# A change to a kernel

A Trainium2 kernel in Tile for eight cores. Each change is traced through the code before it is run; then its result is given, and at the end why.

## The inputs

From the reference program:

~~~python
kernel_name = 'mk_macaron_d1_jaxref_r4_2dcbd9'
~~~

The reference program's inputs, by name, type and shape, before any split over the cores:

~~~text
L0_attn_x: bfloat16 [8, 512, 512]
L0_attn_Wq: bfloat16 [512, 1024]
L0_attn_Wk: bfloat16 [512, 256]
L0_attn_Wv: bfloat16 [512, 128]
L0_attn_Wo: bfloat16 [512, 512]
L0_attn_lq1: bfloat16 [16, 32]
L0_attn_lq2: bfloat16 [16, 32]
L0_attn_lk1: bfloat16 [16, 32]
L0_attn_lk2: bfloat16 [16, 32]
L0_attn_rms_w: bfloat16 [32]
L0_ffn_router_w: bfloat16 [512, 16]
L0_ffn_router_b: bfloat16 [16]
L0_ffn_expert_w: bfloat16 [512, 512]
L0_ffn_expert_b: bfloat16 [512]
~~~

## The kernel

This version passes the check below. Parts that the changes do not touch are left out, as marked.

~~~python
import contextlib
import numpy as np
import ml_dtypes
import concourse.tile as tile
import concourse.bass as bass
from concourse import mybir
from concourse.libnrt import PhysicalAddress, get_dma_mask_from_physical, logical_to_physical_core_id
F32 = mybir.dt.float32
F16 = mybir.dt.float16
BF16 = mybir.dt.bfloat16
I32 = mybir.dt.int32
ALU = mybir.AluOpType
ACTF = mybir.ActivationFunctionType
AX = mybir.AxisListType
# ... lines 15 to 21 left out
def _consts():
    p = np.arange(128)
    ident = np.eye(128, dtype=np.float32)
    sel32 = (p[:, None] % 32 == p[None, :] % 32).astype(np.float32)
    m32 = np.where(np.arange(32)[None, :] > (p[:, None] % 32), NEG, 0.0).astype(np.float32)
    ones = np.ones((128, 128), np.float32)
    mk = np.zeros((128, 4, 128), np.float32)
    for jj in range(4):
        mk[:, jj, :] = np.where(p[None, :] > 32 * jj + (p[:, None] % 32), NEG, 0.0)
    cb = np.concatenate([ident, ones, sel32, m32, mk.reshape(128, 512)], axis=1).astype(ml_dtypes.bfloat16)
    theta = (1.0 / 10000.0 ** (np.arange(0, 64, 2, dtype=np.float32) / 64)).astype(np.float32).reshape(2, 1, 16)
    sign = np.array([-1.0, 1.0], np.float32).reshape(1, 2, 1)
    rope = np.zeros((128, 4, 2, 64), np.float32)
    for t in range(4):
        for q in range(128):
            ang = np.float32(128 * t + q) * np.broadcast_to(theta, (2, 2, 16))
            rope[q, t, 0] = np.cos(ang).reshape(-1)
            rope[q, t, 1] = (np.sin(ang) * sign).reshape(-1)
    rope = rope.reshape(128, 512).astype(np.float16)
# ... lines 41 to 43 left out
    k16 = np.arange(16)
    selr = np.zeros((128, 256), np.float32)
    for r2 in range(2):
        for k in range(16):
            R, e = k // 2, k % 2
            selr[k, r2 * 128:(r2 + 1) * 128] = ((e_ == e) & (part * 2 + r2 == R))
    blk = (e_[:, None] == e_[None, :]).astype(np.float32)
    oht = (thr[:, None] == k16[None, :]).astype(np.float32)
    ohe = (e_[:, None] == np.arange(2)[None, :]).astype(np.float32)
    pick = np.zeros((128, 128), np.float32)
    pick[0, :] = 1
    pick[64, :] = 1
    lamsel = np.zeros((128, 128), np.float32)
    lamoh = np.zeros((128, 4), np.float32)
    for h in range(16):
# ... lines 59 to 65 stand in the diff
    for r in range(7):
        ci[:, r] = thr.astype(np.int64) << (26 - 4 * r)
    return cb, rope, cf, cs, ci, c16
def kernel(tc, ins, outs):
# ... lines 70 to 80 left out
    with contextlib.ExitStack() as es:
        P1 = es.enter_context(tc.sbuf_pool(name="persist", bufs=1))
        W = es.enter_context(tc.sbuf_pool(name="work", bufs=2))
        W4 = es.enter_context(tc.sbuf_pool(name="work4", bufs=4))
        PE_ = es.enter_context(tc.psum_pool(name="pse", bufs=4))
        PD = es.enter_context(tc.psum_pool(name="psd", bufs=2))
        PM = es.enter_context(tc.psum_pool(name="psm", bufs=1))
# ... lines 88 to 98 left out
        nc.scalar.activation(warm[:, 1:2], warm[:, 0:1], ACTF.Exp)
        nc.sync.dma_start(out=cb[:, 128:256], in_=cb_d[:, 128:256])
        cf = P1.tile([128, cf_np.shape[1]], F32, name="cf")
        nc.sync.dma_start(out=cf[:], in_=cf_d[:])
# ... lines 103 to 105 left out
        Wkv = P1.tile([128, 4, 400], BF16, name="Wkv")
        nc.sync.dma_start(out=Wkv[:, :, 384:400], in_=ins["L0_ffn_router_w"].rearrange("(c p) n -> p c n", p=128))
        nc.sync.dma_start(out=Wkv[:, :, 0:256], in_=ins["L0_attn_Wk"].rearrange("(c p) n -> p c n", p=128))
# ... lines 109 to 115 stand in the diff
        nc.sync.dma_start(out=be[:], in_=ins["L0_ffn_expert_b"].rearrange("(o n) -> o n", o=1))
        cs = P1.tile([16, 388], F32, name="cs")
        nc.sync.dma_start(out=cs[:], in_=cs_d[:])
        ci = P1.tile([128, 8], I32, name="ci")
        nc.sync.dma_start(out=ci[:], in_=ci_d[:])
        c16 = P1.tile([128, 144], F16, name="c16")
# ... lines 122 to 124 left out
        for i, nm in enumerate(["lq1", "lk1", "lq2", "lk2"]):
# ... lines 126 to 131 left out
            nc.sync.dma_start(out=rmsw[32 * g:32 * g + 32, :], in_=ins["L0_attn_rms_w"].rearrange("(d o) -> d o", o=1))
        ident = cb[:, 0:128]
        ones = cb[:, 128:256]
# ... lines 135 to 146 stand in the diff
        ident16 = c16[:, 16:144]
        state = {}
        def weight_prep():
            csr_ps = PM.tile([128, 16], F32, name="csr_ps", tag="mm")
            for c in range(4):
                nc.tensor.matmul(csr_ps[:], ones, rw[:, c, :], start=(c == 0), stop=(c == 3))
            rb_ps = PM.tile([128, 16], F32, name="rb_ps", tag="mm")
            nc.tensor.matmul(rb_ps[:], ones[0:1, :], rb[:], start=True, stop=True)
# ... lines 155 to 159 left out
        def attn_prep():
            vt = P1.tile([128, 4, 4, 33], BF16, name="vt")
            nc.gpsimd.memset(vt[:], 1.0)
            kz = P1.tile([128, 4, 2, 512], F16, name="kz")
            nc.gpsimd.memset(kz[:], 0.0)
            state.update(kz=kz, vt=vt)
        def lambda_steps():
# ... lines 167 to 171 left out
            yield
            ls = W.tile([16, 2], F32, name="ls")
            nc.vector.tensor_reduce(out=ls[:], in_=lp[:], axis=AX.X, op=ALU.add)
            le = W.tile([16, 2], F32, name="le")
            nc.scalar.activation(le[:], ls[:], ACTF.Exp)
            yield
# ... lines 178 to 190 left out
        def stats(tag):
# ... lines 192 to 195 left out
            rstd = P1.tile([128, 4], F32, name="rstd" + tag)
# ... lines 197 to 210 left out
        class FFN:
# ... lines 212 to 217 left out
            def pre_steps(self, t, l0):
# ... lines 219 to 227 left out
                nc.scalar.activation(ex[:], l2[:], ACTF.Exp, bias=mx[:], scale=1.0, accum_out=sm[:])
                yield
# ... lines 230 to 233 left out
                nc.tensor.transpose(stp, self.Sx[:, t, :], identf)
                yield
                nc.vector.tensor_copy(self.ST[:, t * 128:(t + 1) * 128], stp)
            def normed(self, t):
                nc.gpsimd.tensor_scalar(out=self.xn[:, t, :], in0=self.x[:, t, :], scalar1=self.mv[:, t, 0:1], scalar2=self.rstd[:, t:t + 1], op0=ALU.subtract, op1=ALU.mult)
            def turned(self, t):
                tr(self.xn[:, t, :], self.xT, t)
            def expert(self, t):
                u = PE_.tile([128, 512], F32, name="u", tag="en")
                for c in range(4):
                    nc.tensor.matmul(u[:], self.xT[:, c, t * 128:(t + 1) * 128], We[:, c, :], start=(c == 0), stop=False)
                nc.tensor.matmul(u[:], ones[0:1, :], be[:], start=False, stop=True)
                nc.scalar.mul(self.y[:, t, :], u[:], 0.5)
            def exchange(self):
                self.recv = P1.tile([16, 512], F32, name="recv" + self.tag, tag="recv")
                with tc.collective(replica_groups=RG, shared_outs=[self.recv[:]], sems=1) as cc:
                    (sem,) = cc.sems
                    inc = cc.remote_dma_broadcast_einops(self.recv[:], self.ST[:], remote_sem=sem, rearrange="R (S e) t -> S (R e) t")
                    cc.wait_inc(sem, inc, acquire=[self.recv[:]])
            def select(self, fill=lambda where: None):
                tag, recv = self.tag, self.recv
                vps = [PE_.tile([128, 512], F32, name="vps%d" % i, tag="en")[:] for i in range(2)]
                for r2 in range(2):
                    nc.tensor.matmul(vps[r2], selr[0:16, r2 * 128:(r2 + 1) * 128], recv[:], start=True, stop=True)
                vals_t = P1.tile([128, 1024], F32, name="vals" + tag, tag="vals")
# ... lines 259 to 264 stand in the diff
                bs_i = P1.tile([128, NR], I32, name="bs_i" + tag)
                nc.vector.memset(lo_i[:, 0:1], 0)
# ... lines 267 to 273 stand in the diff
                    tot = PM.tile([128, 16], F32, name="tot", tag="mm")
                    for e in range(2):
                        pe = slice(64 * e, 64 * e + 64)
                        nc.tensor.matmul(tot[pe, :], cnt[pe, 0:1].broadcast_to([64, 64]), c16[pe, 0:16], start=True, stop=True)
                    if r + 1 < NR:
                        nc.vector.tensor_tensor(out=bs_i[:, r:r + 1], in0=lo_i[:, r:r + 1], in1=ci[:, r + 1:r + 2], op=ALU.bitwise_or)
                    fill(r)
# ... lines 281 to 283 left out
                    nc.vector.tensor_scalar(out=j2[:, 1:16], in0=tot[:, 1:16], scalar1=255.5, scalar2=float(2 ** 23 if big else 2 ** (23 - s)),
                                            op0=ALU.is_ge, op1=ALU.add, accum_out=idx[:])
# ... lines 286 to 291 left out
                nc.vector.tensor_scalar(out=tsel[:], in0=ohe, scalar1=lo_i[:, NR:NR + 1].bitcast(F32), scalar2=None, op0=ALU.mult)
                tps = PM.tile([128, 2], F32, name="tps", tag="mm")
                nc.tensor.matmul(tps[:], pick, tsel[:], start=True, stop=True)
# ... lines 295 to 297 left out
                with tc.collective(replica_groups=RG, shared_outs=[tall[:]], sems=1) as cc:
                    (sem,) = cc.sems
                    inc = cc.remote_dma_broadcast_einops(tall[:], tmine[:], remote_sem=sem, repeat="R p f -> S p R f")
                    cc.wait_inc(sem, inc, acquire=[tall[:]])
                fill("wait")
# ... lines 303 to 312 left out
        st, mv, rstd = f1.st, f1.mv, f1.rstd
        xrT = P1.tile([128, 4, 512], BF16, name="xrT", tag="xrT")
        lg = PM.tile([128, 4, 16], F32, name="lg1", tag="at")
        vxe = P1.tile([128, 4], F32, name="vxe")
        stdx = P1.tile([128, 4], F32, name="stdx")
# ... lines 318 to 332 left out
        def keep_warm(n):
            wps = PD.tile([128, 512], F32, name="wps", tag="dT")
            for i in range(n):
                nc.tensor.matmul(wps[:], ident, x_sb[:, i % 4, :], start=True, stop=True)
        keep_warm(7)
        def b16(ap):
            return ap.unsqueeze(2).broadcast_to([128, 4, 16])
        xn = P1.tile([128, 4, 512], BF16, name="xn1", tag="x1a")
        def norm(eng, t):
            eng.tensor_scalar(out=xn[:, t, :], in0=x_sb[:, t, :], scalar1=mv[:, t, 0:1], scalar2=rstd[:, t:t + 1], op0=ALU.subtract, op1=ALU.mult)
        l1 = W.tile([128, 4, 16], F32, name="l1a")
        nc.vector.tensor_tensor(out=l1[:], in0=csr[:].unsqueeze(1).broadcast_to([128, 4, 16]), in1=b16(mv[:, :, 0]), op=ALU.mult)
        nc.vector.tensor_tensor(out=l1[:], in0=lg[:], in1=l1[:], op=ALU.add)
        nc.vector.tensor_tensor(out=l1[:], in0=l1[:], in1=b16(rstd[:]), op=ALU.mult)
        nc.vector.tensor_tensor(out=l1[:], in0=l1[:], in1=rbb[:].unsqueeze(1).broadcast_to([128, 4, 16]), op=ALU.add)
        mx = W.tile([128, 4], F32, name="mx4")
        nc.vector.tensor_reduce(out=mx[:], in_=l1[:], axis=AX.X, op=ALU.max)
        nc.vector.tensor_tensor(out=l1[:], in0=l1[:], in1=b16(mx[:]), op=ALU.subtract)
        nc.scalar.activation(f1.Sx[:], l1[:], ACTF.Exp)
        lgr = P1.tile([128, 4, 16], F32, name="lgr")
        nc.scalar.copy(lgr[:], lg[:])
        norm(nc.vector, 0)
        sm = W.tile([128, 4], F32, name="sm4")
        nc.vector.tensor_reduce(out=sm[:], in_=f1.Sx[:], axis=AX.X, op=ALU.add)
# ... lines 357 to 359 left out
        for t in range(4):
            nc.tensor.transpose(stp[:, t, :], f1.Sx[:, t, :], identf)
        sv = stp[:].rearrange("e t n -> e (t n)")
# ... lines 363 to 369 stand in the diff
        cov = P1.tile([128, 4], F32, name="cov")
        yr = P1.tile([128, 4, 16], F32, name="yr")
        sy = P1.tile([128, 2, 4], F32, name="sy")
        my = P1.tile([128, 4], F32, name="my")
        def tr(src, dst, t):
            tp = PD.tile([128, 4, 128], BF16, name="tpf", tag="dT")
            for c in range(4):
                nc.tensor.transpose(tp[:, c, :], src[:, c * 128:(c + 1) * 128], ident)
            nc.scalar.copy(dst[:, :, t * 128:(t + 1) * 128], tp[:])
        for t in range(1, 4):
            norm(nc.vector, t)
# ... lines 381 to 386 stand in the diff
            T = ycT if part else xnT
            if ci == 0:
                Rs[part, t] = W.tile([128, 20, 64], F16, name="R", bufs=3)
            R = Rs[part, t]
            ps = PE_.tile([128, 512], F32, name="pj", tag="en")
            wn = 400 if ci == 2 else 512
            for c in range(4):
                wt = Wkv[:, c, 0:wn] if ci == 2 else Wq[:, c, 512 * ci:512 * ci + 512]
                nc.tensor.matmul(ps[:, 0:wn], T[:, c, t * 128:(t + 1) * 128], wt, start=(c == 0), stop=(c == 3))
            if ci < 2:
                nc.scalar.copy(R[:, 8 * ci:8 * ci + 8, :].rearrange("p h (a w i) -> p (h a) w i", a=2, w=2),
                               ps[:].rearrange("p (m i w) -> p m w i", i=16, w=2))
            else:
                nc.scalar.mul(R[:, 16:20, :].rearrange("p h (a w i) -> p (h a) w i", a=2, w=2),
                              ps[:, 0:256].rearrange("p (m i w) -> p m w i", i=16, w=2), float(1.0 / np.sqrt(D)))
                nc.scalar.copy(AB[:, part, t, 1280:1408], ps[:, 256:384])
                if part:
                    nc.scalar.copy(yr[:, t, :], ps[:, 384:400])
# ... lines 405 to 410 left out
        def rope1(part, t):
            T1 = W.tile([128, 20, 64], F16, name="T1", bufs=3)
            T2 = W.tile([128, 20, 64], F16, name="T2", bufs=3)
            Ts[part, t] = T1, T2
            nc.vector.tensor_tensor(out=T1[:], in0=Rs[part, t][:], in1=rope[:, t, 0, :].unsqueeze(1).broadcast_to([128, 20, 64]), op=ALU.mult)
        def rope2(part, t):
            R = Rs.pop((part, t))
            T1, T2 = Ts.pop((part, t))
            sin = rope[:, t, 1, :].rearrange("p (a w i) -> p a w i", a=2, w=2)
            for w in range(2):
                nc.vector.tensor_tensor(out=half(T2[:], w), in0=half(R[:], 1 - w), in1=sin[:, :, w, :].unsqueeze(1).broadcast_to([128, 20, 2, 16]), op=ALU.mult)
            eng = nc.vector if (part, t) == (1, 3) else nc.gpsimd
            for a in range(2):
                eng.tensor_tensor(out=AB[:, part, t, 0:1024].rearrange("p (a h g e) -> p a g h e", a=2, h=4, g=4)[:, a], in0=q4(T1[:], a), in1=q4(T2[:], a), op=ALU.add)
            eng.tensor_tensor(out=AB[:, part, t, 1024:1280].rearrange("p (a g e) -> p g a e", a=2, g=4), in0=k4(T1[:]), in1=k4(T2[:]), op=ALU.add)
        def expert1(t):
            u = PD.tile([128, 512], F32, name="u1", tag="dT")
            for c in range(4):
                nc.tensor.matmul(u[:], xnT[:, c, t * 128:(t + 1) * 128], We[:, c, :], start=(c == 0), stop=False)
            nc.tensor.matmul(u[:], ones[0:1, :], be[:], start=False, stop=True)
            nc.scalar.activation(y1[:, t, :], u[:], ACTF.Copy, scale=0.5, accum_out=sy[:, 0, t:t + 1])
            sqj = W.tile([128, 512], BF16, name="sqj")
            nc.scalar.activation(sqj[:], u[:], ACTF.Square, scale=0.5, accum_out=sy[:, 1, t:t + 1])
        def centre(t):
            nc.vector.tensor_scalar(out=my[:, t:t + 1], in0=sy[:, 0, t:t + 1], scalar1=1.0 / 512, scalar2=None, op0=ALU.mult)
# ... lines 436 to 442 stand in the diff
            peq.append((name, need, f, a))
        def V(name, need, f, *a):
            dvq.append((name, need, f, a))
        def pA(t):
            for i in range(3):
                P("A%d%d" % (t, i), None, proj, 0, t, i)
        def pC(t):
            P("c%d" % t, "yc%d" % t, lambda: tr(ycs[t][:], ycT, t))
        def pB(t):
            for i in range(3):
                P("B%d%d" % (t, i), None, proj, 1, t, i)
        def pU(t):
            P("U%d" % t, None, expert1, t)
        def vR(p, t):
            V("R%d%d" % (p, t), "AB"[p] + "%d2" % t, rope1, p, t)
            V("S%d%d" % (p, t), None, rope2, p, t)
        def vA(t):
            vR(0, t)
        def vB(t):
            vR(1, t)
        def vY(t):
# ... lines 464 to 472 stand in the diff
            if need and need not in done:
                return False
            dvq.pop(0)
            f(*a)
            done.add(name)
            return True
        def run_p():
            name, need, f, a = peq[0]
            while need and need not in done:
                if not run_v():
                    raise RuntimeError(name)
            peq.pop(0)
            f(*a)
            done.add(name)
        def lagged(k):
# ... lines 488 to 490 left out
            if need and (need not in done or need in recent[-k:]):
# ... lines 492 to 494 left out
        def beat(npe, ndv, lag=1):
            for _ in range(npe):
                if peq:
                    recent.append(peq[0][0])
                    run_p()
                    if peq and peq[0][0][0] == "c" and peq[0][1] in done:
                        run_p()
            for _ in range(ndv):
                lagged(lag)
        def fill(where):
            if where == "wait":
                while peq:
# ... lines 507 to 521 stand in the diff
        nc.gpsimd.tensor_scalar(out=sqm[:], in0=sy[:, 1, :], scalar1=1.0 / 512, scalar2=None, op0=ALU.mult)
        nc.gpsimd.tensor_tensor(out=vy[:], in0=sqm[:], in1=vy[:], op=ALU.subtract)
        nc.vector.tensor_tensor(out=cov[:], in0=cov[:], in1=stdx[:], op=ALU.mult)
# ... lines 525 to 527 left out
        nc.vector.tensor_tensor(out=al[:, 0, :], in0=al[:, 0, :], in1=cov[:], op=ALU.add)
        nc.vector.tensor_tensor(out=al[:, 0, :], in0=al[:, 0, :], in1=f1.w[:], op=ALU.mult)
        nc.vector.tensor_tensor(out=al[:, 0, :], in0=al[:, 0, :], in1=vxe[:], op=ALU.add)
        nc.gpsimd.tensor_tensor(out=al[:, 0, :], in0=al[:, 0, :], in1=mhalf[:, 0:4], op=ALU.pow)
        nc.vector.tensor_tensor(out=al[:, 1, :], in0=al[:, 0, :], in1=stdx[:], op=ALU.mult)
# ... lines 533 to 563 stand in the diff
        Wor = P1.tile([128, 4, 16], BF16, name="Wor")
        def router_side():
            nb = W.tile([128, 4, 16], F32, name="nb")
            for t in range(4):
                nc.vector.scalar_tensor_tensor(out=nb[:, t, :], in0=csr[:], scalar=my[:, t:t + 1], in1=yr[:, t, :], op0=ALU.mult, op1=ALU.subtract)
            for t in range(4):
                nc.vector.scalar_tensor_tensor(out=nbase[:, t, :], in0=nb[:, t, :], scalar=f1.w[:, t:t + 1], in1=lgr[:, t, :], op0=ALU.mult, op1=ALU.subtract)
            yield
            for h in range(4):
                tp = PM.tile([128, 4, 128], BF16, name="tpw", tag="mm")
                for c in range(4):
                    nc.tensor.transpose(tp[:, c, :], Wo[:, h, 128 * c:128 * c + 128], ident)
                yield
                nc.vector.tensor_copy(WoT[:, h], tp[:])
                yield
            wps = PM.tile([128, 4, 16], F32, name="wor_ps", tag="mm")
            for h in range(4):
                for c in range(4):
                    nc.tensor.matmul(wps[:, h, :], WoT[:, h, c, :], rw[:, c, :], start=(c == 0), stop=(c == 3))
            yield
            nc.vector.tensor_copy(Wor[:], wps[:])
        def residual():
            for t in range(4):
                nc.gpsimd.tensor_scalar(out=x1[:, t, :], in0=y1[:, t, :], scalar1=f1.w[:, t:t + 1], scalar2=None, op0=ALU.mult)
                yield
                nc.gpsimd.tensor_tensor(out=x1[:, t, :], in0=x1[:, t, :], in1=x_sb[:, t, :], op=ALU.add)
                yield
        x2 = P1.tile([128, 4, 512], F32, name="x2", tag="Wq")
        Z2all = P1.tile([128, 16, 4], F32, name="Z2all")
        Zall = P1.tile([128, 16, 4, 2], F32, name="Zall")
# ... lines 594 to 599 stand in the diff
            slots[0] ^= 1
# ... lines 601 to 607 stand in the diff
            if j >= 8:
                o = ((15 - j) % 4) * 4096
                return eeb[:, o:o + 4096].rearrange("p (g a n) -> p g a n", g=4, a=2)
            o = (order_small.index(j) % 4) * 2048
            return ees[:, o:o + 2048].rearrange("p (g a n) -> p g a n", g=4, a=2)
# ... lines 613 to 673 stand in the diff
                    cs = slice(128 * ch, 128 * ch + 128)
                    nc.tensor.matmul(dT[:, i, ch, :], ee[:, g, 0, cs], dg[:, g, :], start=True, stop=False)
# ... lines 676 to 682 stand in the diff
            PT = d["PT%d" % gs[0]]
            if gs[0] == 0:
                d["att"] = att_view()
            for i, g in enumerate(gs):
                for ch in range(nch):
                    nc.tensor.matmul(d["att"][:, g, :], PT[:, i, ch, :], vt[:, ch, g, :], start=(ch == 0), stop=(ch == nch - 1))
        def slow1(j, g):
            n = 32 * (j + 1)
            if g == 0:
                J[j] = dict(nmx=W4.tile([128, 4, 2], F32, name="nmx"), Z=W4.tile([128, 4, 2], F32, name="Z"), ee=[])
            d = J[j]
            if g == 0:
                d["eej"] = ee_view(j)
            ee = d["eej"][:, g]
            tiles = [PE_.tile([128, 512], F32, name="en", tag="en")[:, 0:n] for a in range(2)]
            for a in range(2):
                nc.tensor.matmul(tiles[a], qT[:, a, j, :, :].rearrange("p h q -> p (h q)"), kz[:, g, a, 0:n], start=True, stop=False)
                nc.tensor.matmul(tiles[a][:, n - 32:n], ident, m32, start=False, stop=True)
            for a in range(2):
                nc.vector.tensor_reduce(out=d["nmx"][:, g, a:a + 1], in_=tiles[a], axis=AX.X, op=ALU.max, negate=True)
            for a in range(2):
                nc.scalar.activation(ee[:, a, 0:n], tiles[a], ACTF.Exp, bias=d["nmx"][:, g, a:a + 1], scale=1.0, accum_out=d["Z"][:, g, a:a + 1])
            nc.gpsimd.tensor_tensor(out=ee[:, 0, n - 32:n], in0=ee[:, 0, n - 32:n], in1=m32f, op=ALU.add)
            d["ee"].append(ee)
        def slow_small(j):
            d = J[j]
            Z = d["Z"]
            d["rz"] = rz = W4.tile([128, 4, 2], F32, name="rz")
            nc.vector.reciprocal(rz[:], Z[:])
            d["c"] = c_ = W4.tile([128, 4], F32, name="cc_")
            zl = W4.tile([128, 4], F32, name="zl")
            nc.gpsimd.tensor_tensor(out=zl[:], in0=Z[:, :, 0], in1=lam[:], op=ALU.mult)
            nc.gpsimd.tensor_tensor(out=c_[:], in0=zl[:], in1=rz[:, :, 1], op=ALU.mult)
            d["M"] = W4.tile([128, 4], F32, name="M")
            d["att"] = att_view()
        def slow2(j, g):
            d = J[j]
            n = 32 * (j + 1)
            nch = (n + 127) // 128
            npad = nch * 128
            gi = g % 2
            if gi == 0:
                d["dT"] = PD.tile([128, 2, 4, 128], BF16, name="dT", tag="dT")
                d["PT"] = W.tile([128, 2, 4, 128], BF16, name="PTs", tag="R", bufs=3)
            dT, PT, ee, M, rz = d["dT"], d["PT"], d["ee"][g], d["M"], d["rz"]
            dd = W.tile([128, 512], BF16, name="dd", tag="T1", bufs=3)
            e1c = W.tile([128, 512], BF16, name="e1c", tag="T1", bufs=3)
            (nc.gpsimd if j < 8 else nc.vector).tensor_scalar(out=e1c[:, 0:n], in0=ee[:, 1, 0:n], scalar1=d["c"][:, g:g + 1], scalar2=None, op0=ALU.mult)
            nc.vector.tensor_tensor(out=dd[:, 0:n], in0=ee[:, 0, 0:n], in1=e1c[:, 0:n], op=ALU.subtract)
            nc.vector.tensor_reduce(out=M[:, g:g + 1], in_=dd[:, 0:n], axis=AX.X, op=ALU.max)
            dn = W.tile([128, 512], BF16, name="dn", tag="T2", bufs=3)
            if npad > n:
                nc.gpsimd.memset(dn[:, n:npad], NEG)
            nc.vector.tensor_scalar(out=dn[:, 0:n], in0=dd[:, 0:n], scalar1=M[:, g:g + 1], scalar2=rz[:, g, 0:1], op0=ALU.subtract, op1=ALU.mult)
            for ch in range(nch):
                nc.tensor.transpose(dT[:, gi, ch, :], dn[:, ch * 128:(ch + 1) * 128], ident)
            if gi == 1:
                nc.scalar.activation(PT[:, :, 0:nch, :], dT[:, :, 0:nch, :], ACTF.Exp)
                for k in range(2):
                    gg = g - 1 + k
# ... lines 743 to 777 stand in the diff
            yield
            aTs = W.tile([128, 4, 4, 32], BF16, name="aTs", tag="yc", bufs=4)
            nc.vector.tensor_scalar(out=aTs[:].rearrange("p h j q -> p j h q"), in0=aT[:], scalar1=state["rmsws"][:], scalar2=None, op0=ALU.mult)
            yield
# ... lines 782 to 787 left out
            yield
            l0 = W.tile([128, 16], F32, name="l0")
            nc.vector.tensor_tensor(out=l0[:], in0=lg2, in1=nbase[:, t, :], op=ALU.subtract)
            nc.vector.tensor_tensor(out=x2[:, t, :], in0=op[:], in1=x1[:, t, :], op=ALU.add)
            yield
# ... lines 793 to 843 stand in the diff
        nc.vector.tensor_scalar(out=ok1[:], in0=zf, scalar1=1e-30, scalar2=None, op0=ALU.is_ge)
        okc = W.tile([128, 2], F32, name="okc")
        nc.vector.tensor_scalar(out=zf, in0=zf, scalar1=1e30, scalar2=None, op0=ALU.is_le)
        nc.vector.tensor_tensor(out=ok1[:], in0=ok1[:], in1=zf, op=ALU.mult)
        nc.vector.tensor_reduce(out=okc[:, 0:1], in_=ok1[:], axis=AX.X, op=ALU.add)
        z2v = Z2all[:]
# ... lines 850 to 853 left out
        nc.vector.tensor_reduce(out=okc[:, 1:2], in_=ok2[:, 0], axis=AX.XY, op=ALU.add)
        okp = PM.tile([1, 2], F32, name="okp", tag="mm")
        nc.tensor.matmul(okp[:], onecol, okc[:], start=True, stop=True)
        oks = W.tile([1, 1], F32, name="oks")
        nc.vector.tensor_reduce(out=oks[:], in_=okp[:], axis=AX.X, op=ALU.add)
# ... lines 859 to 861 left out
        with tc.If(badr == 1):
            for j in range(17):
                for g in range(4):
                    if j < 16:
                        slow1(j, g)
# ... lines 867 to 873 stand in the diff
        manual = contextlib.ExitStack()
        manual.enter_context(tc.manual_schedule(engines={ET.PE, ET.Activation, ET.DVE, ET.Pool}))
        f2.exchange()
        f2.y = P1.tile([128, 4, 512], F32, name="yf2", tag="AB")
        f2.x = x2
        f2.xn = P1.tile([128, 4, 512], BF16, name="xn2", tag="x1a")
        f2.xT = P1.tile([128, 4, 512], BF16, name="xnT2", tag="xrT")
# ... lines 881 to 887 stand in the diff
            if r < 4:
                f2.turned(r)
# ... lines 890 to 893 left out
        for t in range(4):
            nc.vector.scalar_tensor_tensor(out=x3[:, t, :], in0=f2.y[:, t, :], scalar=f2.w[:, t:t + 1], in1=x2[:, t, :], op0=ALU.mult, op1=ALU.add)
# ... lines 896 to 914 left out
~~~

## The check

Each version is built for the chip and then run in the instruction-level simulator with its race detector on. The run must end, and the outputs must be finite and agree with the reference within bounds. A version can fail by a data race, a semaphore race, a deadlock, NaN or inf, wrong values, a read of memory that it has not written, or a refusal by the build. The simulator fills memory that was never written with NaN and refuses most reads of bytes that still belong to an earlier tile. Tile gives a tile its slot at its first write; tiles of one tag take their slots in the order in which the code first writes them, while other ready work may be reordered; a deadlock over slots is found when the kernel is built.

## Change 1, to the kernel above

~~~diff
--- before.py
+++ after.py
@@ -59,7 +59,7 @@
         lamsel[h, :] = (p // 32 == h % 4)
         lamoh[h, h // 4] = 1
     m32f = m32
-    cf = np.concatenate([np.full((128, 4), -0.5, np.float32), ident, ohe, pick, m32f, np.ones((128, 1), np.float32)], axis=1).astype(np.float32)
+    cf = np.concatenate([np.full((128, 16), -0.5, np.float32), ident, ohe, pick, m32f, np.ones((128, 1), np.float32)], axis=1).astype(np.float32)
     cs = np.concatenate([selr, lamsel, lamoh], axis=1)[0:16].astype(np.float32)
     c16 = np.concatenate([oht, ident], axis=1).astype(np.float16)
     ci = np.zeros((128, 8), np.int32)
@@ -109,7 +109,7 @@
         nc.sync.dma_start(out=Wkv[:, :, 256:384], in_=ins["L0_attn_Wv"].rearrange("(c p) n -> p c n", p=128))
         rope = P1.tile([128, 4, 2, 64], F16, name="rope")
         nc.sync.dma_start(out=rope[:], in_=rope_d[:].rearrange("p (t s n) -> p t s n", t=4, s=2))
-        We_t = P1.tile([128, 4096], BF16, name="We", tag="We")
+        We_t = P1.tile([128, 2048], BF16, name="We", tag="We")
         We = We_t[:, 0:2048].rearrange("p (c n) -> p c n", c=4)
         nc.sync.dma_start(out=We, in_=ins["L0_ffn_expert_w"].rearrange("(c p) n -> p c n", p=128))
         be = P1.tile([1, 512], BF16, name="be")
@@ -135,12 +135,13 @@
         sel32 = cb[:, 256:384]
         m32 = cb[:, 384:416]
         mk = cb[:, 416:928].rearrange("p (j k) -> p j k", j=4)
-        onecol = cf[:, 294:295]
+        onecol = cf[:, 306:307]
         mhalf = cf[:, 0:4]
-        identf = cf[:, 4:132]
-        ohe = cf[:, 132:134]
-        pick = cf[:, 134:262]
-        m32f = cf[:, 262:294]
+        mhalf16 = cf[:, 0:16]
+        identf = cf[:, 16:144]
+        ohe = cf[:, 144:146]
+        pick = cf[:, 146:274]
+        m32f = cf[:, 274:306]
         selr = cs[:, 0:256]
         lamsel = cs[:, 256:384]
         lamoh = cs[:, 384:388]
@@ -259,6 +260,7 @@
                 nc.vector.tensor_copy(vals_t[:, 0:512], vps[0])
                 nc.scalar.copy(vals_t[:, 512:1024], vps[1])
                 vals = vals_t[:]
+                fill("vps")
                 NR = 6
                 lo_i = P1.tile([128, NR + 1], I32, name="lo_i" + tag)
                 thr_i = P1.tile([128, NR], I32, name="thr_i" + tag)
@@ -267,7 +269,7 @@
                 for r in range(NR):
                     s = 26 - 4 * r
                     th = ci[:, 0:1] if r == 0 else thr_i[:, r:r + 1]
-                    junk = P1.tile([128, 1024], BF16, name="junk")
+                    junk = P1.tile([128, 1024], BF16, name="junk", tag="dgx")
                     cnt = W.tile([128, 1], F16, name="cnt")
                     nc.vector.tensor_scalar(out=junk[:], in0=vals, scalar1=th.bitcast(F32), scalar2=0.0,
                                             op0=ALU.is_ge, op1=ALU.add, accum_out=cnt[:])
@@ -363,7 +365,7 @@
         nc.vector.tensor_copy(f1.ST[:, 0:256], sv[:, 0:256])
         nc.scalar.copy(f1.ST[:, 256:512], sv[:, 256:512])
         f1.exchange()
-        xnT = P1.tile([128, 4, 512], BF16, name="xnT")
+        xnT = P1.tile([128, 4, 512], BF16, name="xnT", tag="xnT")
         ycT = P1.tile([128, 4, 512], BF16, name="ycT", tag="xrT")
         AB = P1.tile([128, 2, 4, 1408], F16, name="AB", tag="AB")
         y1 = P1.tile([128, 4, 512], F32, name="y1", tag="y")
@@ -381,6 +383,7 @@
         for t in range(4):
             tr(xn[:, t, :], xnT, t)
         keep_warm(3)
+        nc.gpsimd.tensor_tensor(out=stdx[:], in0=vxe[:], in1=rstd[:], op=ALU.mult)
         attn_prep()
         Rs, Ts, ycs = {}, {}, {}
         def proj(part, t, ci):
@@ -436,7 +439,7 @@
             ycs[t] = W.tile([128, 512], BF16, name="yc", bufs=4)
             nc.vector.tensor_scalar(out=ycs[t][:], in0=y1[:, t, :], scalar1=my[:, t:t + 1], scalar2=None, op0=ALU.subtract)
         def covar(t):
-            cvj = W.tile([128, 512], BF16, name="cvj")
+            cvj = W.tile([128, 512], BF16, name="cvj", tag="sqj")
             nc.vector.tensor_tensor_reduce(out=cvj[:], in0=xn[:, t, :], in1=ycs[t][:], scale=1.0, scalar=0.0, op0=ALU.mult, op1=ALU.add, accum_out=cov[:, t:t + 1])
         peq, dvq, done = [], [], set()
         def P(name, need, f, *a):
@@ -464,9 +467,9 @@
             V("yc%d" % t, "U%d" % t, centre, t)
         def vC(t):
             V("cv%d" % t, "U%d" % t, covar, t)
-        for f, a in ((pA, 0), (pA, 1), (pU, 0), (pU, 1), (pU, 2), (pC, 0), (pU, 3), (pC, 1), (pA, 2), (pC, 2), (pB, 0), (pC, 3), (pA, 3), (pB, 1), (pB, 2), (pB, 3)):
+        for f, a in ((pA, 0), (pA, 1), (pU, 0), (pU, 1), (pA, 2), (pU, 2), (pC, 0), (pC, 1), (pA, 3), (pU, 3), (pB, 0), (pC, 2), (pB, 1), (pC, 3), (pB, 2), (pB, 3)):
             f(a)
-        for f, a in ((vA, 0), (vA, 1), (vY, 0), (vY, 1), (vY, 2), (vY, 3), (vA, 2), (vC, 0), (vB, 0), (vC, 1), (vA, 3), (vC, 2), (vB, 1), (vC, 3), (vB, 2), (vB, 3)):
+        for f, a in ((vA, 0), (vA, 1), (vY, 0), (vY, 1), (vA, 2), (vC, 0), (vY, 2), (vA, 3), (vC, 1), (vY, 3), (vB, 0), (vC, 2), (vB, 1), (vC, 3), (vB, 2), (vB, 3)):
             f(a)
         def run_v():
             name, need, f, a = dvq[0]
@@ -507,15 +510,17 @@
                     beat(1, 1)
                 while dvq:
                     run_v()
+                keep_warm(8)
+            elif where == "vps":
+                beat(3, 1, 1)
             else:
                 next(lams, None)
                 beat(2, 2, 2)
-        while peq[0][0] != "U2":
+        while peq[0][0] != "A20":
             beat(1, 1)
         lams = lambda_steps()
         next(lams)
         f1.select(fill)
-        nc.gpsimd.tensor_tensor(out=stdx[:], in0=vxe[:], in1=rstd[:], op=ALU.mult)
         vy = P1.tile([128, 4], F32, name="vy")
         nc.gpsimd.tensor_tensor(out=vy[:], in0=my[:], in1=my[:], op=ALU.mult)
         sqm = P1.tile([128, 4], F32, name="sqm")
@@ -533,31 +538,53 @@
         nc.vector.tensor_tensor(out=al[:, 2, :], in0=al[:, 0, :], in1=f1.w[:], op=ALU.mult)
         qT = P1.tile([128, 2, 16, 4, 32], F16, name="qT")
         kz, vt, lam = state["kz"], state["vt"], state["lam"]
-        dgx = P1.tile([128, 4, 2, 128], F16, name="dgx")
+        dgx = P1.tile([128, 4, 2, 128], F16, name="dgx", tag="dgx")
         for t in range(4):
             for i in range(2):
                 nc.vector.tensor_scalar(out=dgx[:, t, i, :], in0=ident16, scalar1=al[:, 1 + i, t:t + 1], scalar2=None, op0=ALU.mult)
-        def combine(t):
+        def combine_k(t):
             ps = PE_.tile([128, 2, 128], F32, name="ck", tag="en")
             for a in range(2):
                 for i in range(2):
                     nc.tensor.matmul(ps[:, a, :], AB[:, i, t, 1024 + 128 * a:1152 + 128 * a], dgx[:, t, i, :], start=(i == 0), stop=(i == 1))
             for g in range(4):
                 pg = slice(32 * g, 32 * g + 32)
-                nc.scalar.copy(kz[pg, g, :, 128 * t:128 * t + 128], ps[pg, :, :])
-            for a in range(2):
-                ps = PE_.tile([128, 4, 128], F32, name="cq", tag="en")
-                for h in range(4):
-                    o = 512 * a + 128 * h
-                    for i in range(2):
-                        nc.tensor.matmul(ps[:, h, :], AB[:, i, t, o:o + 128], dgx[:, t, i, :], start=(i == 0), stop=(i == 1))
-                nc.vector.tensor_copy(qT[:, a, 4 * t:4 * t + 4, :, :], ps[:].rearrange("p h (j q) -> p j h q", q=32))
-            ps = PE_.tile([128, 128], F32, name="cv", tag="en")
-            for i in range(2):
-                nc.tensor.matmul(ps[:], dgx[:, t, i, :], AB[:, i, t, 1280:1408], start=(i == 0), stop=(i == 1))
-            nc.scalar.copy(vt[:, t, :, 0:32], ps[:].rearrange("p (g d) -> p g d", g=4))
+                dst = kz[pg, g, :, 128 * t:128 * t + 128]
+                if t % 2:
+                    nc.vector.tensor_copy(dst, ps[pg, :, :])
+                else:
+                    nc.scalar.copy(dst, ps[pg, :, :])
+        def combine_q(t, a, pool, tag):
+            ps = pool.tile([128, 4, 128], F32, name="cq", tag=tag)
+            for h in range(4):
+                o = 512 * a + 128 * h
+                for i in range(2):
+                    nc.tensor.matmul(ps[:, h, :], AB[:, i, t, o:o + 128], dgx[:, t, i, :], start=(i == 0), stop=(i == 1))
+            dst = qT[:, a, 4 * t:4 * t + 4, :, :]
+            src = ps[:].rearrange("p h (j q) -> p j h q", q=32)
+            if a:
+                nc.scalar.copy(dst, src)
+            else:
+                nc.vector.tensor_copy(dst, src)
+        def combine_v():
+            ps = PD.tile([128, 4, 128], F32, name="cv", tag="dT")
+            for t in range(4):
+                for i in range(2):
+                    nc.tensor.matmul(ps[:, t, :], dgx[:, t, i, :], AB[:, i, t, 1280:1408], start=(i == 0), stop=(i == 1))
+            nc.scalar.copy(vt[:, :, :, 0:32], ps[:].rearrange("p t (g d) -> p t g d", g=4))
         for t in range(4):
-            combine(t)
+            combine_k(t)
+        for a in range(2):
+            combine_q(3, a, PE_, "en")
+        def combine_rest():
+            for t in (1, None, 2, 0):
+                if t is None:
+                    combine_v()
+                    yield
+                else:
+                    for a in range(2):
+                        combine_q(t, a, PD, "dT")
+                        yield
         x1 = y1
         nbase = P1.tile([128, 4, 16], F32, name="nbase")
         WoT = P1.tile([128, 4, 4, 128], BF16, name="WoT", tag="xrT")
@@ -594,6 +621,7 @@
         lamc = state["lamc"]
         f2 = FFN("f2")
         J = {}
+        avs = [P1.tile([128, 2, 4, 4, 33], F32, name="av%d" % i, tag=("vals", "xnT")[i]) for i in range(2)]
         atb = PM.tile([128, 512], F32, name="atb", tag="at")
         slots = [0]
         def att_view():
@@ -601,7 +629,7 @@
             o = 132 * slots[0]
             return atb[:, o:o + 132].rearrange("p (g d) -> p g d", g=4)
         eeb = P1.tile([128, 16384], BF16, name="eeb", tag="big")
-        ees = P1.tile([128, 8192], BF16, name="ees", tag="AB")
+        ees = P1.tile([128, 8192], BF16, name="ees")
         order = [15, 7, 14, 6, 13, 5, 4, 12, 3, 11, 2, 10, 1, 0, 9, 8]
         order_small = [j for j in order if j < 8]
         def ee_view(j):
@@ -613,61 +641,74 @@
         def units(j):
             k = 4 if j < 4 else 2 if j < 8 else 1
             return [list(range(g, g + k)) for g in range(0, 4, k)]
-        def s1(j, gs):
+        def s1a(j, gs):
             n = 32 * (j + 1)
             k = len(gs)
-            g0 = gs[0]
-            if g0 == 0:
+            if gs[0] == 0:
                 J[j] = dict(nmx=W4.tile([128, 4, 2], F32, name="nmxf", bufs=8), ee=ee_view(j))
-            d = J[j]
-            ee = d["ee"]
-            if g0 == 0 and n % 128:
-                nc.gpsimd.memset(ee[:, :, :, n:128 * ((n + 127) // 128)], 0.0)
-            en = []
+                if n % 128:
+                    nc.gpsimd.memset(J[j]["ee"][:, :, :, n:128 * ((n + 127) // 128)], 0.0)
+            d = J[j]
+            d["en%d" % gs[0]] = en = []
             for a in range(2):
                 e = PE_.tile([128, k, 512 // k], F32, name="en", tag="en")
                 for i, g in enumerate(gs):
                     nc.tensor.matmul(e[:, i, 0:n], qT[:, a, j, :, :].rearrange("p h q -> p (h q)"), kz[:, g, a, 0:n], start=True, stop=False)
                     nc.tensor.matmul(e[:, i, n - 32:n], ident, m32, start=False, stop=True)
                 en.append(e)
+        def s1max(j, gs):
+            d = J[j]
+            n = 32 * (j + 1)
+            g0, k = gs[0], len(gs)
             for a, m in ((0, min(n, 64)), (1, n)):
-                nc.vector.tensor_reduce(out=d["nmx"][:, g0:g0 + k, a], in_=en[a][:, :, 0:m], axis=AX.X, op=ALU.max, negate=True)
+                nc.vector.tensor_reduce(out=d["nmx"][:, g0:g0 + k, a], in_=d["en%d" % g0][a][:, :, 0:m], axis=AX.X, op=ALU.max, negate=True)
+                yield
+        def s1b(j, gs):
+            d = J[j]
+            n = 32 * (j + 1)
+            en = d["en%d" % gs[0]]
             for a in range(2):
                 for i, g in enumerate(gs):
-                    nc.scalar.activation(ee[:, g, a, 0:n], en[a][:, i, 0:n], ACTF.Exp, bias=d["nmx"][:, g, a:a + 1], scale=1.0, accum_out=Zall[:, j, g, a:a + 1])
+                    nc.scalar.activation(d["ee"][:, g, a, 0:n], en[a][:, i, 0:n], ACTF.Exp, bias=d["nmx"][:, g, a:a + 1], scale=1.0, accum_out=Zall[:, j, g, a:a + 1])
         def small(j):
             d = J[j]
             ee = d["ee"]
             d["rz"] = rz = W4.tile([128, 4, 2], F32, name="rzf", bufs=8)
             nc.vector.reciprocal(rz[:], Zall[:, j, :, :])
+            yield
             nc.vector.tensor_tensor(out=rz[:], in0=lamc[:], in1=rz[:], op=ALU.mult)
+            es = W.tile([128, 4, 2, 32], F32, name="es")
+            nc.gpsimd.tensor_tensor(out=es[:], in0=ee[:, :, :, 0:32], in1=rz[:].unsqueeze(3).broadcast_to([128, 4, 2, 32]), op=ALU.mult)
+            ds = W.tile([128, 4, 32], F32, name="ds")
+            nc.gpsimd.tensor_tensor(out=ds[:], in0=es[:, :, 0, :], in1=es[:, :, 1, :], op=ALU.add)
+            if j == 0:
+                nc.gpsimd.tensor_tensor(out=ds[:], in0=ds[:], in1=m32f.unsqueeze(1).broadcast_to([128, 4, 32]), op=ALU.add)
             d["dg"] = dg = W4.tile([128, 4, 128], BF16, name="dg")
-            for g in range(4):
-                nc.gpsimd.tensor_scalar(out=dg[:, g, :], in0=ident, scalar1=rz[:, g, 0:1], scalar2=None, op0=ALU.mult)
-            es = W.tile([128, 4, 2, 32], F32, name="es")
-            nc.vector.tensor_tensor(out=es[:], in0=ee[:, :, :, 0:32], in1=rz[:].unsqueeze(3).broadcast_to([128, 4, 2, 32]), op=ALU.mult)
-            ds = W.tile([128, 4, 32], F32, name="ds")
-            nc.vector.tensor_tensor(out=ds[:], in0=es[:, :, 0, :], in1=es[:, :, 1, :], op=ALU.add)
-            if j == 0:
-                nc.vector.tensor_tensor(out=ds[:], in0=ds[:], in1=m32f.unsqueeze(1).broadcast_to([128, 4, 32]), op=ALU.add)
+            nc.gpsimd.tensor_tensor(out=dg[:], in0=ident.unsqueeze(1).broadcast_to([128, 4, 128]), in1=rz[:, :, 0:1].broadcast_to([128, 4, 128]), op=ALU.mult)
+            yield
+            yield "lag"
             d["nM"] = nM = W4.tile([128, 4], F32, name="nMf", bufs=8)
             nc.vector.tensor_reduce(out=nM[:], in_=ds[:], axis=AX.X, op=ALU.max, negate=True)
+            yield
             nc.vector.scalar_tensor_tensor(out=nM[:], in0=rz[:, :, 1], scalar=-1.0, in1=nM[:], op0=ALU.mult, op1=ALU.min)
+            ready.extend((j, u) for u in units(j))
+            yield
         def prep_t(j, gs):
             d = J[j]
             n = 32 * (j + 1)
             npad = 128 * ((n + 127) // 128)
             k = len(gs)
             d["t%d" % gs[0]] = t_ = W4.tile([128, k, 512 // k], BF16, name="t_")
+            wait_s2.append((j, gs))
             for i, g in enumerate(gs):
                 nc.vector.tensor_scalar(out=t_[:, i, 0:npad], in0=d["ee"][:, g, 1, 0:npad], scalar1=d["rz"][:, g, 1:2], scalar2=d["nM"][:, g:g + 1], op0=ALU.mult, op1=ALU.add)
+                yield
         def s2(j, gs):
             d = J[j]
             nch = (j + 4) // 4
             k = len(gs)
             ee, dg, t_ = d["ee"], d["dg"], d["t%d" % gs[0]]
-            dT = PD.tile([128, k, 4 // k, 128], F32, name="dT", tag="dT")
-            d["PT%d" % gs[0]] = PT = W4.tile([128, k, 4 // k, 128], BF16, name="PT")
+            d["dT"] = dT = PD.tile([128, k, 4 // k, 128], F32, name="dT", tag="dT")
             for i, g in enumerate(gs):
                 for ch in range(nch):
                     last = ch == nch - 1
@@ -676,7 +717,12 @@
                     nc.tensor.matmul(dT[:, i, ch, :], t_[:, i, cs], ident, start=False, stop=not last)
                     if last:
                         nc.tensor.matmul(dT[:, i, ch, :], mk[:, j % 4, :], ident, start=False, stop=True)
-            nc.scalar.activation(PT[:, :, 0:nch, :], dT[:, :, 0:nch, :], ACTF.Exp)
+        def s2a(j, gs):
+            d = J[j]
+            nch = (j + 4) // 4
+            k = len(gs)
+            d["PT%d" % gs[0]] = PT = W4.tile([128, k, 4 // k, 128], BF16, name="PT")
+            nc.scalar.activation(PT[:, :, 0:nch, :], d["dT"][:, :, 0:nch, :], ACTF.Exp)
         def s2b(j, gs):
             d = J[j]
             nch = (j + 4) // 4
@@ -743,35 +789,34 @@
                     for ch in range(nch):
                         nc.tensor.matmul(d["att"][:, gg, :], PT[:, k, ch, :], vt[:, ch, gg, :], start=(ch == 0), stop=(ch == nch - 1))
         T = {}
-        def s3(j):
+        def gather_att(j):
             t = j // 4
-            av_t = W4.tile([128, 4, 33], F32, name="av")
-            av = av_t[:]
-            nc.vector.tensor_copy(av, J[j]["att"])
-            nc.gpsimd.tensor_copy(Z2all[:, j, :], av[:, :, 32])
+            if t not in T:
+                T[t] = [avs[t // 2][:, t % 2], 0]
+            T[t][1] += 1
+            nc.vector.tensor_copy(T[t][0][:, j % 4], J[j]["att"])
             del J[j]
-            if t not in T:
-                T[t] = [W.tile([128, 4, 4, 32], BF16, name="an"), 0]
-            T[t][1] += 1
-            done = T[t][1] == 4
-            an = T[t][0]
-            yield
-            sq = W4.tile([128, 4, 32], F32, name="sq")
-            nc.gpsimd.tensor_tensor(out=sq[:], in0=av[:, :, 0:32], in1=av[:, :, 0:32], op=ALU.mult)
-            z2 = W4.tile([128, 4], F32, name="z2")
+            return s3(t) if T[t][1] == 4 else None
+        def s3(t, eng=None):
+            eng = eng or nc.gpsimd
+            av = T.pop(t)[0].rearrange("p j g d -> p (j g) d")
+            nc.gpsimd.tensor_copy(Z2all[:, 4 * t:4 * t + 4, :].rearrange("p j g -> p (j g)"), av[:, :, 32])
+            sq = W.tile([128, 16, 32], F32, name="sq", tag="R", bufs=3)
+            eng.tensor_tensor(out=sq[:], in0=av[:, :, 0:32], in1=av[:, :, 0:32], op=ALU.mult)
+            z2 = W.tile([128, 16], F32, name="z2")
             nc.vector.scalar_tensor_tensor(out=z2[:], in0=av[:, :, 32], scalar=1e-8, in1=av[:, :, 32], op0=ALU.mult, op1=ALU.mult)
             yield
-            ss = W4.tile([128, 4], F32, name="ss")
+            yield
+            ss = W.tile([128, 16], F32, name="ss")
             nc.vector.tensor_reduce(out=ss[:], in_=sq[:], axis=AX.X, op=ALU.add)
+            yield
             nc.vector.scalar_tensor_tensor(out=ss[:], in0=ss[:], scalar=1.0 / 32, in1=z2[:], op0=ALU.mult, op1=ALU.add)
-            yield
-            nc.gpsimd.tensor_tensor(out=ss[:], in0=ss[:], in1=mhalf[:, 0:4], op=ALU.pow)
-            yield
-            nc.vector.tensor_tensor(out=an[:, j % 4], in0=av[:, :, 0:32], in1=ss[:].unsqueeze(2).broadcast_to([128, 4, 32]), op=ALU.mult)
-            if not done:
-                return
-            del T[t]
-            yield "heavy"
+            nc.gpsimd.tensor_tensor(out=ss[:], in0=ss[:], in1=mhalf16, op=ALU.pow)
+            yield
+            yield
+            an = W.tile([128, 4, 4, 32], BF16, name="an", tag="sqj")
+            nc.vector.tensor_tensor(out=an[:].rearrange("p j g d -> p (j g) d"), in0=av[:, :, 0:32], in1=ss[:].unsqueeze(2).broadcast_to([128, 16, 32]), op=ALU.mult)
+            yield
             aT = PM.tile([128, 4, 4, 32], BF16, name="aT", tag="mm")
             for jj in range(4):
                 nc.tensor.transpose(aT[:, jj, :, :].rearrange("p h q -> p (h q)"), an[:, jj, :, :].rearrange("p g d -> p (g d)"), ident)
@@ -793,51 +838,58 @@
             f2.sf(t, x2[:, t, :])
             yield
             yield from f2.pre_steps(t, l0[:])
-        wait_small, wait_s2, wait_av, tails, heavy = [], [], [], [], []
-        def slot(k=1):
-            if wait_s2:
-                jg = wait_s2.pop(0)
-                s2(*jg)
-            else:
-                jg = None
-            if wait_av:
-                j, gs = wait_av.pop(0)
-                s2b(j, gs)
-                if gs[-1] == 3:
-                    tails.append(s3(j))
-                    next(tails[-1])
-            if jg:
-                wait_av.append(jg)
-            if wait_small and wait_small[0][1] <= 0:
-                j = wait_small.pop(0)[0]
-                small(j)
-                wait_s2.extend((j, u) for u in units(j))
-            for w in wait_small:
-                w[1] -= 1
-            if wait_s2:
-                prep_t(*wait_s2[0])
-            for tl in list(tails):
-                if tl in heavy:
-                    continue
-                r = next(tl, "end")
-                if r is not None:
-                    tails.remove(tl)
-                if r == "heavy":
-                    heavy.append(tl)
-            for _ in range(max(k, min(len(heavy), 2))):
-                if heavy and next(heavy[0], "end") == "end":
-                    heavy.pop(0)
-        side, side2 = residual(), router_side()
-        for j in order:
-            for u in units(j):
-                s1(j, u)
-                slot()
-                next(side, None)
-                next(side2, None)
-                if u[-1] == 3:
-                    wait_small.append([j, 0])
-        while wait_small or wait_s2 or wait_av or tails or heavy:
-            slot(2)
+        ready, wait_s2, wait_av, smalls, heavy = [], [], [], [], []
+        sides = [combine_rest(), router_side(), residual()]
+        def slot(nxt, cur):
+            s2u = wait_s2.pop(0) if wait_s2 else None
+            if s2u:
+                s2(*s2u)
+            if nxt:
+                s1a(*nxt)
+            if cur:
+                s1b(*cur)
+            if s2u:
+                s2a(*s2u)
+            avu = wait_av.pop(0) if wait_av else None
+            if avu:
+                s2b(*avu)
+            lanes = []
+            if nxt:
+                lanes.append(s1max(*nxt))
+            if avu and avu[1][-1] == 3:
+                h = gather_att(avu[0])
+                if h:
+                    heavy.append(h)
+            lanes += smalls
+            if ready and len(wait_s2) < 2:
+                lanes.append(prep_t(*ready.pop(0)))
+            for sd in list(sides):
+                if next(sd, "end") == "end":
+                    sides.remove(sd)
+            left = 1 if nxt else 3
+            while lanes or (heavy and left):
+                for ln in list(lanes):
+                    r = next(ln, "end")
+                    if r == "end" and ln in smalls:
+                        smalls.remove(ln)
+                    if r is not None:
+                        lanes.remove(ln)
+                if heavy and left:
+                    left -= 1
+                    if next(heavy[0], "end") == "end":
+                        heavy.pop(0)
+            if cur and cur[1][-1] == 3:
+                smalls.append(small(cur[0]))
+            if s2u:
+                wait_av.append(s2u)
+        todo = [(j, u) for j in order for u in units(j)]
+        s1a(*todo[0])
+        for _ in s1max(*todo[0]):
+            pass
+        for i, u in enumerate(todo):
+            slot(todo[i + 1] if i + 1 < len(todo) else None, u)
+        while smalls or ready or wait_s2 or wait_av or heavy:
+            slot(None, None)
         manual.close()
         ok1 = W.tile([128, 128], F32, name="ok1")
         zf = Zall[:].rearrange("p a b c -> p (a b c)")
@@ -867,7 +919,7 @@
                     if j > 0:
                         slow2(j - 1, g)
                 if j > 0:
-                    for _ in s3(j - 1):
+                    for _ in gather_att(j - 1) or ():
                         pass
                 if j < 16:
                     slow_small(j)
@@ -881,7 +933,7 @@
         for t in range(2):
             f2.normed(t)
         def fill2(r):
-            if r == "wait":
+            if r in ("wait", "vps"):
                 return
             if r < 2:
                 f2.normed(r + 2)
~~~

### Trace

1. Hunks in diff order.
 - `cf` gets 16 columns of -0.5, and the views are renumbered.
 - `We_t` shrinks from 4096 to 2048 columns.
 - `mhalf16` is new.
 - `select` calls `fill("vps")`.
 - `junk` moves to tag "dgx", `xnT` gets a tag, `stdx` is computed earlier, `cvj` moves to "sqj".
 - The P and V queues are reordered, and `fill` gains a "vps" branch and `keep_warm(8)`.
 - `dgx` shares its slot with `junk`. `combine` is split into `combine_k`, `combine_q`, `combine_v`, `combine_rest`; the last runs in `slot` on PD "dT".
 - `avs` is on tags "vals" and "xnT". `ees` leaves "AB".
 - `s1`, `small`, `s2`, `s3` become generators or split pieces, and `slot` is rewritten.
 - The fallback calls `gather_att`. `fill2` ignores "vps".

2. `cf` columns: 16+128+2+128+32+1 = 307. The views are 0:16, 16:144, 144:146, 146:274, 274:306, 306:307. All six agree, and the tile width comes from `cf_np.shape[1]`. `We` reads columns 0:2048 only, and 2048 columns exist.

3. `stdx` moves ahead of `attn_prep()`. Is `vxe` written by then? Its writer is in a left-out line. The old read stood just after `f1.select`; the left-out lines between the new and old places stand between `proj` and `rope1` and in or just after `lagged`. The writer therefore very probably precedes both places. `rstd` is already read by `norm`.

4. Queues. P now reads A0, A1, U0, U1, A2, U2, c0, c1, A3, U3, B0, c2, B1, c3, B2, B3. V reads R/S00, R/S01, yc0, yc1, R/S02, cv0, yc2, R/S03, cv1, yc3, R/S10 and on. Can `run_p` raise? c0 and c1 need yc0 and yc1, behind A02 and A12, which are done. c2 needs yc2, behind A22, U0 and U2, all earlier in P. c3 needs yc3, behind A32, U1 and U3, all earlier. Each B_t follows c_t. No need is unreachable. The stop name "A20" exists, and `beat(3, 1, 1)` then runs A20 to A22.

5. Ring "R", 3 slots: the fourth tile belongs to A30. Eight beats precede A20; R00 runs at beat 4 and S00 at beat 5, so the first slot's readers come earlier in code. `vps` holds two "en" tiles, both copied before `fill("vps")`.

6. Tag sharing. `junk` is 2048 bytes and so is `dgx`. The order is six f1 junks, `dgx`, then f2's junks. The last `dgx` reader is in `combine_rest`, which ends within seven slots, before `f2.select`. `avs` is 2·4·4·33·4 = 4224 bytes; f1's `vals` is finished with before it, and f2's `vals` comes after the fallback block. `xnT` is read only by projections and `expert1`. `cvj` and `sqj` have no readers, so `an` may follow them. `sq` is 2048 bytes in "R", whose tile is 2560.

7. `qT` order. Before the loop only t=3 is written. `todo` starts with 15 (units 0 to 3), 7 (4, 5), 14 (6 to 9). `s1a` of unit 4, j=7, t=1, is called in slot 3. `combine_rest` runs `combine_q(1,0)` in slot 0, `combine_q(1,1)` in slot 1, `combine_v` in slot 2, t=2 in slots 3 and 4, t=0 in slots 5 and 6. The t=2 rows are first read by j=11 (unit 25) and t=0 by j=3 (unit 24). Every read follows its write. `kz` is complete before the loop. `vt` column 32 keeps the memset 1.0.

8. `AB` is read through slot 6 while `ees` is first written in slot 4 (j=7). If the two still shared a slot this would be a cycle. The line `ees = P1.tile([128, 8192], BF16, name="ees")` has no tag "AB", so that closes it. `f2.y` on "AB" comes after the loop.

9. Pipeline timing. With f the slot of a j's last `s1b`, `small` runs its first half in f+1, and its second half with `ready.extend` in f+2. `prep_t` is no earlier than f+3, one unit per slot; `s2` is a slot after `prep_t`, `s2b` a slot after that. Prep slots: 15 at 6–9, 7 at 10–11, 14 at 12–15, 6 at 16–17, 13 at 18–21, 5 at 22–23, 4 at 24–25, 12 at 26–29, 3 at 30, 11 at 31–34, 2 at 35, 10 at 36–39, 1 at 40, 0 at 41, 9 at 42–45, 8 at 46–49.

10. `dg` has 4 slots. Does a write meet an unread tile? j=13 writes in slot 16 after 15's last `s2` in 10; j=3 in 25 after 13's in 22; j=10 in 34 after 12's in 30; j=1 in 35 after 3's in 31. The tightest is j=0 in slot 36, reusing 11's, last read in 35. j=8 writes in 44, after 10's in 40. The ring never waits on a later instruction. `rz`, `nMf` and `nmxf` have 8 slots.

11. `ee` reuse: 11 takes 15's region from slot 25 (last read 10); 10's memset is in slot 29 against 16; 9 in 35 against 22; 8 in 39 against 30. Small j: 3 in 24 against 12, 2 in 28 against 18, 1 in 33 against 24, 0 in 34 against 26. No live value is overwritten. Padding to `npad` is still zeroed, in `s1a`.

12. PSUM. "en": `cur` 2 plus `nxt` 2 fill 4 slots, and the pair before was read by the previous slot's `s1b`. "dT": `s2a` reads in the same slot as `s2`. The first `s2` is in slot 7, after `combine_rest`. "mm", 1 slot: `router_side` holds it across slots 1 to 10; the first heavy tail appears when j=4 is gathered, about slot 27. `combine_v` puts four closed groups in one bank; the Trainium skill's PSUM page says `first_mm` clears bits, not data, so finished groups keep their sums. `atb` alternates halves, and the gather is traced before the next `s2b`.

13. Operand legality: the GpSimd work moved in `small` and `s3` touches only SBUF (`ee`, `rz`, `ident`, `av`), and the Trainium skill's PSUM page bars GpSimd only from PSUM. The vector copies into `kz` read one PSUM input on the same partitions. The `qT` and `vt` patterns have three free dimensions.

14. `s3(t)`: all four j rows of `avs[t // 2][:, t % 2]` are written before it starts, and `Z2all` rows 4t to 4t+3 match. `T.pop` lets the fallback rebuild. Whether left-out lines of `s3` name `j` cannot be seen; the printed ones use `t`. Each generator ends, so `slot(None, None)` terminates.

15. Space: `ees` adds 16384 bytes, with about 300 for `avs` padding and `cf`. Released: `We` 4096, `junk` 2048, `cvj` 2048, `an` 2048, `av` 2176, `sq` 2048, in all 14464. Net growth is about 2.2 KiB, if no left-out tile holds tag "We" larger. The total cannot be formed from the printed lines, so this stays the open risk.

16. No printed line gives a fault. The riskiest new access is the late read of `AB` and late write of `qT` by `combine_rest`; it closes with the untagged `ees` and with slots 0 and 1 preceding `s1a` of j=7 in slot 3. The remaining doubt is a refusal for space. The forecast is a pass.

Verdict before the run: it passes the check (chance of passing: 75 in 100).

### Result

The version passed the check.

## Why change 1 passed

A near version deadlocked:

~~~text
concourse.bass_interp.DeadlockException: Deadlock detected!
Tile av_2055 (needed by I-2056, InstTensorCopy from kernel.py::796) is waiting for a slot of tag 'av' (without tag= or offset=, a tile's tag is its name) of pool 'work' (bufs=2); all of that tag's slots are held by av_1259, av_1331.
If the tiles on a line above must be live at the same time, raise bufs= for their tag or give some of them another tag.
Core 0, ins I-2057, InstTensorReduce from kernel.py::663 deadlocked waiting for instruction I-2056, InstTensorCopy from kernel.py::796 to start in instruction I-2057
[cut]
~~~

From that version to this one:

~~~diff
--- before.py
+++ after.py
@@ -366,5 +366,5 @@
         nc.scalar.copy(f1.ST[:, 256:512], sv[:, 256:512])
         f1.exchange()
-        xnT = P1.tile([128, 4, 512], BF16, name="xnT")
+        xnT = P1.tile([128, 4, 512], BF16, name="xnT", tag="xnT")
         ycT = P1.tile([128, 4, 512], BF16, name="ycT", tag="xrT")
         AB = P1.tile([128, 2, 4, 1408], F16, name="AB", tag="AB")
@@ -622,4 +622,5 @@
         f2 = FFN("f2")
         J = {}
+        avs = [P1.tile([128, 2, 4, 4, 33], F32, name="av%d" % i, tag=("vals", "xnT")[i]) for i in range(2)]
         atb = PM.tile([128, 512], F32, name="atb", tag="at")
         slots = [0]
@@ -792,5 +793,5 @@
             t = j // 4
             if t not in T:
-                T[t] = [W.tile([128, 4, 4, 33], F32, name="av"), 0]
+                T[t] = [avs[t // 2][:, t % 2], 0]
             T[t][1] += 1
             nc.vector.tensor_copy(T[t][0][:, j % 4], J[j]["att"])
@@ -799,5 +800,5 @@
         def s3(t, eng=None):
             eng = eng or nc.gpsimd
-            av = T.pop(t)[0][:].rearrange("p j g d -> p (j g) d")
+            av = T.pop(t)[0].rearrange("p j g d -> p (j g) d")
             nc.gpsimd.tensor_copy(Z2all[:, 4 * t:4 * t + 4, :].rearrange("p j g -> p (j g)"), av[:, :, 32])
             sq = W.tile([128, 16, 32], F32, name="sq", tag="R", bufs=3)
~~~

The place that could most easily have broken is the storage for gathered attention. `order` opens group t=3 with j=15, then t=1 with j=7. j=4 completes t=1 in slot 27, j=12 completes t=3 in slot 31, and j=3 opens t=0 in slot 32.

In the near version these groups took tiles of tag 'av' with bufs=2, from `W.tile([128, 4, 4, 33], F32, name="av")`. A tail advances one step a slot while `nxt` exists, so `s3(1)` reaches its `an` multiply, the last read of its tile, on its sixth step, slot 32. `gather_att(3)` is traced earlier in that slot, before the `while lanes` loop. The first copy into the third tile therefore stands ahead of the vector read that would free its slot.

The message gives the rule: `av_2055`, needed by I-2056, waits while `av_1259` and `av_1331` hold all slots. That these are t=3 and t=1, and that the vector order is fixed there (`manual.close()` follows the loop), is likely.

Now `T[t] = [avs[t // 2][:, t % 2], 0]` gives each of the four groups its own part of two tiles. Their slots, "vals" and "xnT", have no reader left from f1, and the second `vals` follows the fallback.

On a chip. No chip run of this version is shown, and a pass in the simulator leaves that open.

The trace in hindsight. Steps 6 and 14 carry the pass: the `avs` slots are free when first written, and each group has its own rows when `s3` starts. Step 9's prep slots recount correctly, but they were not carried on to compare the sixth tail step with the gather of j=3, both in slot 32. Step 16 put the main risk at `AB` and `qT`, which is a different hazard. Steps 3, 14 and 15 rested on left-out lines: the writer of `vxe`, the rest of `s3`, and the space total. The pass settles all three for this build and simulator run.

To carry over. When per-group tiles replace per-item tiles in a software pipeline, count the groups open at once against bufs, and, where the engine's order is fixed, check that the last read of one of them is issued on its engine before the first write that reuses its slot.
